# A change to a kernel

A Trainium2 kernel in raw Bass. Each change is traced through the code before it is run; then its result is given, and at the end why.

## The inputs

From the reference program:

~~~python
kernel_name = 'mk_seq_preln_d1_jaxref_r4_2e23f5'
_drawn_inputs = setup_inputs
def setup_inputs(seed: int=0):
    np.random.seed(seed)
    _w = jnp.asarray
    def _L0_attn_setup():
        import jax, jax.numpy as jnp
        import numpy as np
        B, T, D_MODEL, D_STATE = (8, 512, 256, 64)
        key = jax.random.key(seed)
        ks = jax.random.split(key, 10)
        def lecun(k, shape):
            fan_in = shape[0]
            return jax.random.normal(k, shape, dtype=jnp.float32) / jnp.sqrt(jnp.float32(fan_in))
        return {'x': jax.random.normal(ks[0], (B, T, D_MODEL), dtype=jnp.float32), 'W_in': lecun(ks[1], (D_MODEL, D_STATE)), 'b_in': jnp.zeros((D_STATE,), dtype=jnp.float32), 'W_gate': lecun(ks[2], (D_MODEL, D_MODEL)), 'b_gate': jnp.zeros((D_MODEL,), dtype=jnp.float32), 'W_out': lecun(ks[3], (D_MODEL, D_MODEL)), 'b_out': jnp.zeros((D_MODEL,), dtype=jnp.float32), 'A': lecun(ks[4], (D_STATE, D_STATE)) * 0.1, 'Bm': lecun(ks[5], (D_STATE, D_STATE)), 'C': lecun(ks[6], (D_MODEL, D_STATE)), 'D': lecun(ks[7], (D_MODEL, D_STATE))}
    _L0_attn_in = _L0_attn_setup()
    def _L0_ffn_setup():
        import jax, jax.numpy as jnp
        import numpy as np
        B, T, D, E = (4, 256, 256, 8)
        HD = 4 * D
        key = jax.random.key(seed)
        k1, k2, k3, k4 = jax.random.split(key, 4)
        std = 0.5 * D ** (-0.5)
        bound = 3.0 ** 0.5 * std
        x = jax.random.normal(k1, (B, T, D), dtype=jnp.float32)
        router_w = jax.random.normal(k2, (E, D), dtype=jnp.float32) * 0.02
        expert_fc = jax.random.uniform(k3, (E, D, HD), dtype=jnp.float32, minval=-bound, maxval=bound)
        expert_proj = jax.random.normal(k4, (E, D, HD), dtype=jnp.float32) * 0.02
        return {'x': x, 'router_w': router_w, 'expert_fc': expert_fc, 'expert_proj': expert_proj}
    _L0_ffn_in = _L0_ffn_setup()
    _d = {'L0_attn_x': _L0_attn_in['x'], 'L0_attn_W_in': _L0_attn_in['W_in'], 'L0_attn_b_in': _L0_attn_in['b_in'], 'L0_attn_W_gate': _L0_attn_in['W_gate'], 'L0_attn_b_gate': _L0_attn_in['b_gate'], 'L0_attn_W_out': _L0_attn_in['W_out'], 'L0_attn_b_out': _L0_attn_in['b_out'], 'L0_attn_A': _L0_attn_in['A'], 'L0_attn_Bm': _L0_attn_in['Bm'], 'L0_attn_C': _L0_attn_in['C'], 'L0_attn_D': _L0_attn_in['D'], 'L0_ffn_router_w': _L0_ffn_in['router_w'], 'L0_ffn_expert_fc': _L0_ffn_in['expert_fc'], 'L0_ffn_expert_proj': _L0_ffn_in['expert_proj']}
    _x0 = _d['L0_attn_x']
    _d['L0_attn_x'] = jax.random.normal(jax.random.fold_in(jax.random.key(seed), 1), (2, 2048, 256), dtype=_x0.dtype)
    del _x0
    return _d
def setup_inputs(seed=0):
    import zlib
    import numpy as np
    out = dict(_drawn_inputs(seed))
    spreads = {'L0_attn_b_in': (0.0, 0.1), 'L0_attn_b_gate': (0.0, 0.324), 'L0_attn_b_out': (0.0, 0.1)}
    factors = {}
    for name, (base, spread) in spreads.items():
        noise = np.random.default_rng([zlib.crc32(name.encode()), seed]).standard_normal(out[name].shape)
        drawn = base * np.exp(spread * noise) if base else spread * noise
        out[name] = jnp.asarray(drawn.astype(out[name].dtype))
    for name, factor in factors.items():
        out[name] = (out[name] * factor).astype(out[name].dtype)
    return out
~~~

## The kernel

This version passes the check below. Parts that the changes do not touch are left out, as marked.

~~~python
from contextlib import ExitStack
import concourse.bass as bass
from concourse import mybir
ALU = mybir.AluOpType
ACT = mybir.ActivationFunctionType
F32 = mybir.dt.float32
F32R = mybir.dt.float32r
I32 = mybir.dt.int32
# ... lines 9 to 19 stand in the diff
    NJ = P
    L = T // NJ
# ... lines 22 to 28 stand in the diff
    WC = KC * HD + HC * D
    EPS = 1e-5
# ... lines 31 to 34 left out
    with ExitStack() as ctx:
        def sem(name):
            return ctx.enter_context(nc.semaphore(name))
        def allocator(stack):
            def sb(name, shape, dt=F32):
                return stack.enter_context(nc.sbuf_tensor(name, shape, dt))
            return sb
        sb = allocator(ctx)
        rows = sb("rows", [P, NB, L, ROW])
# ... lines 44 to 47 left out
        ident = sb("ident", [P, P])
        ones = sb("ones", [P, P])
        tri = sb("tri", [P, P])
        eps_s = sb("eps_s", [P, 1])
# ... lines 52 to 54 left out
        prob = sb("prob", [P, NR, NE])
        pick = sb("pick", [P, NR, NE])
        onehot = sb("onehot", [P, NR, NE])
        count = [sb(f"count{n}", [P, NR, NE]) for n in range(2)]
# ... lines 59 to 64 stand in the diff
        base = sb("base", [P, NE])
        bounds = sb("bounds", [P, NE + 1], I32)
# ... lines 67 to 74 left out
        fetched = sb("fetched", [P, 2, ROW])
# ... lines 76 to 82 left out
        xe = gate_cols[:, 14 * TT:16 * TT].rearrange("p (h d) -> p h d", h=2)
        slot_v = gate_cols[:, 0:NR * NSLOT].rearrange("p (r s) -> p r s", r=NR)
        mixer = ExitStack()
        sb = allocator(mixer)
        hu = sb("hu", [P, L, BC])
# ... lines 88 to 117 stand in the diff
        var_sum = sb("var_sum", [P, L, NB])
        neg_mean = sb("neg_mean", [P, L, NB])
        var = sb("var", [P, L, NB])
        std = sb("std", [P, L, NB])
        rstd = sb("rstd", [P, L, NB])
# ... lines 123 to 128 left out
        sb = allocator(ctx)
        hid_h = sb("hid_h", [P, HC, TT], F32R)
        hid_l = sb("hid_l", [P, HC, TT], F32R)
        wh1 = sb("wh1", [P, WC], F32R)
        wl1 = sb("wl1", [P, WC], F32R)
# ... lines 134 to 143 stand in the diff
        s_const = sem("s_const")
        s_split = sem("s_split")
        s_pmm = sem("s_pmm")
# ... lines 147 to 152 stand in the diff
        s_xn = sem("s_xn")
        s_xt = sem("s_xt")
# ... lines 155 to 157 left out
        s_us = sem("s_us")
        s_g = sem("s_g")
        s_gs = sem("s_gs")
        s_e = sem("s_e")
# ... lines 162 to 171 left out
        s_x1 = sem("s_x1")
        s_bn = sem("s_bn")
        s_mv = sem("s_mv")
# ... lines 175 to 184 stand in the diff
        s_cnt = sem("s_cnt")
        s_hot = sem("s_hot")
# ... lines 187 to 204 left out
        s_res = sem("s_res")
        s_out = sem("s_out")
# ... lines 207 to 214 stand in the diff
                engine.wait_ge(s, value)
            engine.sem_inc(s_tick, 1)
        @block.sync
# ... lines 218 to 242 stand in the diff
            for q in range(4):
                sp.wait_ge(s_nm, (q + 1) * QI)
                sp.wait_ge(s_rc, (q + 1) * QI)
                sp.dma_start(scratch_rows[:, :, q * QI:(q + 1) * QI, :],
                             rows[:, :, q * QI:(q + 1) * QI, :]).then_inc(s_st, 16)
            with sp.Fori(0, NE - 1) as e:
                sp.wait_ge(s_wsd, e + 1)
# ... lines 250 to 255 left out
        def _(pool):
# ... lines 257 to 262 left out
            pool.wait_ge(s_const, 3)
            pool.tensor_copy(powers[:, L, :], ident[0:S, 0:S]).then_inc(s_const, 1)
            pool.memset(eps_s[:], EPS).then_inc(s_const, 1)
            pool.affine_select(out=tri[:], in_=ones[:], compare_op=ALU.is_gt, fill=0.0, base=0,
                               pattern=[[1, P]], channel_multiplier=-1).then_inc(s_const, 1)
            pool.iota(prefer[:], pattern=[[-1, NE]], base=NE, channel_multiplier=0,
                      allow_small_or_imprecise_dtypes=True).then_inc(s_const, 1)
            pool.iota(lane[:], pattern=[[1, P]], base=0, channel_multiplier=0,
# ... lines 271 to 282 stand in the diff
                    c = slice(n * HALF, (n + 1) * HALF)
                    pool.tensor_scalar(wh[par][:, c], wraw[:, c], 1.0, 0.0, ALU.mult, ALU.add).then_inc(s_wsh, 1)
            def low_weights(par, nth):
                pool.wait_ge(s_wsh, (nth + 1) * 2)
                c = slice(HALF, WC)
                pool.tensor_tensor(wl[par][:, c], wraw[:, c], wh[par][:, c].bitcast(F32),
                                   ALU.subtract).then_inc(s_wsp, 1)
            with pool.Fori(0, L) as i:
                pool.wait_ge(s_xn, i + 1)
                for b in range(NB):
# ... lines 293 to 298 stand in the diff
            pool.wait_ge(s_st, 16 * 4)
            pool.wait_ge(s_out, 32)
            def fetch(t):
                pool.tensor_copy(id_in[:], ids[:, bass.ds(t * 2, 2)]).then_inc(s_idc, 1)
# ... lines 303 to 348 left out
        def _(act):
            def copies(n, pairs):
                act.wait_ge(s_pmm, n)
                for dst, src in pairs:
                    last = act.copy(dst, src)
                last.then_inc(s_pcp, 1)
            for n, m in enumerate((1, 2, 4, 8)):
                new = bank[5][0:S, 0:m * S]
                pairs = [(powers[:, L - 2 * m:L - m, :].rearrange("p k s -> p (k s)"), new),
                         (pow_t[:, n, :], bank[2][0:S, 0:S])]
# ... lines 359 to 377 stand in the diff
                    act.wait_ge(s_g, i - 1)
                act.copy(xt_h[:, par, :, :].rearrange("p k c -> p (k c)"), bank[par][:, :]).then_inc(s_xth, 1)
            def block_a(i, par, free, more=True):
# ... lines 381 to 405 stand in the diff
                    act.copy(hu[0:S, bass.ds(i + 1, 1), 0:NJ].rearrange("p o c -> p (o c)"),
                             bank[2][0:S, 0:NJ]).then_inc(s_hs0, 1)
                if upto == 4 * L or 1 <= upto < L + 1:
                    act.wait_ge(s_mv, i)
                    if upto >= 3:
# ... lines 411 to 430 stand in the diff
                act.copy(xe_h[:].rearrange("p k c -> p (k c)"), bank[4][:, :]).then_inc(s_xeh, 1)
# ... lines 432 to 452 left out
        def _(pe):
            def three_pass(dst, lhs, rhs, start, stop):
                pe.matmul(dst, lhs[1], rhs[0], start=start, stop=False)
                pe.matmul(dst, lhs[0], rhs[1], start=False, stop=False)
                return pe.matmul(dst, lhs[0], rhs[0], start=False, stop=stop)
# ... lines 458 to 465 stand in the diff
                one(bank[5][0:S, 0:m * S], tr, powers[:, L - m:L, :].rearrange("p k s -> p (k s)"))
                one(bank[2][0:S, 0:S], powers[:, L - m, :], tr).then_inc(s_pmm, 1)
# ... lines 468 to 490 stand in the diff
                        last = pe.transpose(bank[par][:, k * BC + b * NJ:k * BC + (b + 1) * NJ],
                                            src[:, par, b, k * P:(k + 1) * P], ident[:])
                last.then_inc(done, 1)
            def turn_a(i, par, free):
                pe.wait_ge(s_xn, i + 1)
                if free:
                    pe.wait_ge(s_xtl, i - 1)
                turn(xn, par, s_xt)
            def block_a(i, par, nth):
                pe.wait_ge(s_xtl, i + 1)
# ... lines 501 to 508 stand in the diff
                for m in range(KC):
                    for k in range(KC):
                        w = (w_gate_h[:, k, m * P:(m + 1) * P], w_gate_l[:, k, m * P:(m + 1) * P])
                        last = three_pass(bank[3 + par][:, m * BC:(m + 1) * BC], w, xs(k), k == 0, k == KC - 1)
# ... lines 513 to 538 stand in the diff
            for r in range(4):
# ... lines 540 to 547 left out
            def block_b(i, par, upto=4 * L):
                live = lambda lo, hi: upto == 4 * L or lo <= upto < hi
# ... lines 550 to 569 left out
                if live(1, L + 1):
                    pe.wait_ge(s_yg, i)
                    if upto >= 2:
# ... lines 573 to 601 stand in the diff
            one(bank[0][:, 0:NE], tri[:], total)
            one(bank[1][:, 0:NE], ones[:], total).then_inc(s_cnt, 1)
            for r in range(NR):
                if r % (NR // 2) == 0:
                    pe.wait_ge(s_hot, 1 + r // (NR // 2))
# ... lines 607 to 619 left out
            with pe.Fori(0, NE // 2) as q:
                for par in range(2):
# ... lines 622 to 625 left out
                    with pe.Fori(first, end) as t:
# ... lines 627 to 651 left out
                            last = project(c)
# ... lines 653 to 682 stand in the diff
                for b in range(NB):
                    last = dve.tensor_scalar(xn[:, par, b, :],
                                             rows[:, b, bass.ds(i, 1), 0:D].rearrange("p o d -> p (o d)"),
                                             neg_mean[:, bass.ds(i, 1), b], rstd[:, bass.ds(i, 1), b],
                                             ALU.add, ALU.mult)
                last.then_inc(s_xn, 1)
            def low1(i, par):
                dve.wait_ge(s_xth, i + 1)
# ... lines 691 to 709 stand in the diff
            dve.tensor_copy(sums_t[:], bank67[:, :, 0:S]).then_inc(s_ecp, 1)
            for b in range(NB):
                dve.wait_ge(s_cmm, b + 1)
                dve.tensor_copy(carry[:, 0, b, :], bank[b][0:S, 0:NJ]).then_inc(s_ccp, 1)
# ... lines 714 to 736 left out
            def block_b(i, par, upto=4 * L):
                live = lambda lo, hi: upto == 4 * L or lo <= upto < hi
                if live(0, L - 1):
                    dve.wait_ge(s_h, i + 1)
                    dve.tensor_copy(hu[0:S, bass.ds(i + 1, 1), NJ:BC].rearrange("p o c -> p (o c)"),
                                    bank67[0:S, 1, 0:NJ]).then_inc(s_hs1, 1)
                if live(0, L):
# ... lines 744 to 746 left out
                    dve.tensor_tensor(yg[:, par, :, :], bank[3 + par][:, :].rearrange("p (m c) -> p m c", m=KC),
                                      gate[:, :, bass.ds(i, 1), :].rearrange("p m o c -> p m (o c)"),
# ... lines 749 to 770 stand in the diff
                                            rows[:, b, bass.ds(i - 1, 1), 0:D].rearrange("p o d -> p (o d)"))
                    last.then_inc(s_bn, 1)
                    wait_apart(dve, (s_bn, i))
                    for b in range(NB):
# ... lines 775 to 787 stand in the diff
                block_b(i, i % 2, i)
            chain = [0]
            def link(ins):
                chain[0] += 1
                ins.then_inc(s_rt, 1)
                dve.wait_ge(s_rt, chain[0])
            def over_e(v):
# ... lines 795 to 803 stand in the diff
            link(dve.tensor_reduce(rsum[:], prob[:], AX_X, ALU.add))
# ... lines 805 to 851 left out
            dve.tensor_scalar(ids[:], bank[2][:, 0:NSLOT], float(NTOK), None, ALU.add).then_inc(s_ids, 1)
            def prepare(t):
                dve.wait_ge(s_in, t * 32 + 32)
# ... lines 855 to 862 stand in the diff
                dve.tensor_tensor(xe_l[:].rearrange("p k c -> p (k c)"), bank[4][:, :],
                                  xe_h[:].rearrange("p k c -> p (k c)").bitcast(F32), ALU.subtract).then_inc(s_xel, 1)
# ... lines 865 to 910 left out
def kernel(**inputs):
# ... lines 912 to 915 left out
    g = {k: _np.asarray(v) for k, v in inputs.items()}
# ... lines 917 to 936 stand in the diff
    nc = _bacc.Bacc("TRN2", target_bir_lowering=False, num_devices=1)
    arrays, args = {}, []
    for name, a in lay.items():
        a = _np.ascontiguousarray(a)
        arrays[f"{name}_dram"] = a
        args.append(nc.dram_tensor(f"{name}_dram", a.shape, _mybir.dt.from_np(a.dtype), kind="ExternalInput").ap())
    nb, t, d = lay["x_in"].shape
    args.append(nc.dram_tensor("out_dram", (nb * t, d), _mybir.dt.float32, kind="ExternalOutput").ap())
# ... lines 945 to 947 left out
~~~

## The check

Each version is built for the chip and then run in the instruction-level simulator with its race detector on. The run must end, and the outputs must be finite and agree with the reference within bounds. A version can fail by a data race, a semaphore race, a deadlock, NaN or inf, wrong values, a read of memory that it has not written, or a refusal by the build. The simulator fills memory that was never written with NaN and refuses most reads of bytes that still belong to an earlier tile.

## Change 1, to the kernel above

~~~diff
--- before.py
+++ after.py
@@ -9,11 +9,10 @@
 U32 = mybir.dt.uint32
 AX_X = mybir.AxisListType.X
 P = 128
-def ssm_moe_kernel(nc, x, w_in, b_in, w_gate, b_gate, w_out, b_out, a_mat, ab_t, b_mat, c_t, d_t,
-                   router_t, fc, proj, out):
+def ssm_moe_kernel(nc, x, w_mix, w_gate, w_out, w_out_t, b_out, bias_cols, a_mat, ab, ab_t, cd_t, fc, proj, out):
     NB, T, D = x.shape
     S = a_mat.shape[0]
-    NE = router_t.shape[1]
+    NE = fc.shape[0]
     HD = fc.shape[3]
     KC = D // P
     HC = HD // P
@@ -22,7 +21,8 @@
     NR = NB * L
     NTOK = NB * T
     BC = NB * NJ
-    ROW = D + 2
+    CM, CS = D + NE, D + NE + 1
+    ROW = D + NE + 2
     TT = 2 * P
     NT = NTOK // TT + NE - 1
     NSLOT = 2 * (NT + 2)
@@ -59,6 +59,7 @@
         rmax = sb("rmax", [P, NR])
         rsum = sb("rsum", [P, NR])
         prefer = sb("prefer", [P, NE])
+        sums_r = sb("sums_r", [P, 2, NE])
         tiles_i = sb("tiles_i", [P, NE], I32)
         tiles = sb("tiles", [P, NE])
         ends = [sb(f"ends{n}", [P, NE]) for n in range(2)]
@@ -88,30 +89,29 @@
         xn = sb("xn", [P, 2, NB, D])
         xt_h = sb("xt_h", [P, 2, KC, BC], F32R)
         xt_l = sb("xt_l", [P, 2, KC, BC], F32R)
-        x2t = sb("x2t", [P, 2, KC, BC])
-        u_rows = sb("u_rows", [S, 2, BC])
+        mix = sb("mix", [P, 2, BC])
         yg = sb("yg", [P, 2, KC, BC])
-        w_in_s = sb("w_in_s", [P, KC, 2 * S])
-        w_in_h = sb("w_in_h", [P, KC, 2 * S], F32R)
-        w_in_l = sb("w_in_l", [P, KC, 2 * S], F32R)
+        w_mix_s = sb("w_mix_s", [P, KC, 2 * S])
+        w_mix_h = sb("w_mix_h", [P, KC, 2 * S], F32R)
+        w_mix_l = sb("w_mix_l", [P, KC, 2 * S], F32R)
         w_gate_s = sb("w_gate_s", [P, KC, D])
         w_gate_h = sb("w_gate_h", [P, KC, D], F32R)
         w_gate_l = sb("w_gate_l", [P, KC, D], F32R)
-        w_out_s = sb("w_out_s", [P, KC, D])
-        router_s = sb("router_s", [P, KC, NE])
-        b_in_s = sb("b_in_s", [P, 1])
-        b_gate_s = sb("b_gate_s", [P, KC])
+        w_ext = sb("w_ext", [P, KC, D + NE])
+        w_out_t_s = sb("w_out_t_s", [P, KC, D])
+        bias_s = sb("bias_s", [P, 1 + 2 * KC])
+        b_out_m = sb("b_out_m", [P, KC, P])
         b_out_s = sb("b_out_s", [P, D])
-        ab_t_s = sb("ab_t_s", [S, 2 * S])
-        c_t_s = sb("c_t_s", [S, D])
-        d_t_s = sb("d_t_s", [P, D])
+        ab_t_s = sb("ab_t_s", [P, 2 * S])
+        cd_t_s = sb("cd_t_s", [P, D])
         ycat = sb("ycat", [P, D])
         step_w = sb("step_w", [P, S])
         powers = sb("powers", [S, L + 1, S])
         pow_t = sb("pow_t", [S, 4, S])
         carry_w = sb("carry_w", [S, 10, S])
         carry_t = sb("carry_t", [S, 5, S])
-        chunk_w = sb("chunk_w", [S, L, S])
+        chunk_w = sb("chunk_w", [P, L, S])
+        router_term = sb("router_term", [P, NR, NE])
         stats = sb("stats", [P, L, NB, 6])
         mean_sum = sb("mean_sum", [P, L, NB])
         mean_dif = sb("mean_dif", [P, L, NB])
@@ -134,10 +134,13 @@
         wh, wl = [wh0, wh1], [wl0, wl1]
         lo_hot = wh1[:, 0:NR * P].rearrange("p (r c) -> p r c", r=NR)
         slot_r = wl1[:, 0:NR * NSLOT].rearrange("p (r s) -> p r s", r=NR)
-        bank = [ctx.enter_context(nc.psum_tensor(f"bank{n}", [P, 512], F32)) for n in range(6)]
+        bank01 = ctx.enter_context(nc.psum_tensor("bank01", [P, 2, 512], F32))
+        bank = [bank01[:, 0, :], bank01[:, 1, :]]
+        bank += [ctx.enter_context(nc.psum_tensor(f"bank{n}", [P, 512], F32)) for n in range(2, 6)]
         bank67 = ctx.enter_context(nc.psum_tensor("bank67", [P, 2, 512], F32))
         s_ab = sem("s_ab")
         s_x = [sem(f"s_xq{n}") for n in range(4)]
+        s_wa = sem("s_wa")
         s_wl = sem("s_wl")
         s_rawf = sem("s_rawf")
         s_rawp = sem("s_rawp")
@@ -147,6 +150,10 @@
         s_pcp = sem("s_pcp")
         s_yc = sem("s_yc")
         s_ycs = sem("s_ycs")
+        s_bm = sem("s_bm")
+        s_hu = sem("s_hu")
+        s_rx = sem("s_rx")
+        s_rp = sem("s_rp")
         s_bn0 = sem("s_bn0")
         s_stat = sem("s_stat")
         s_std = sem("s_std")
@@ -175,10 +182,6 @@
         s_nm = sem("s_nm")
         s_std2 = sem("s_std2")
         s_rc = sem("s_rc")
-        s_xn2 = sem("s_xn2")
-        s_xt2 = sem("s_xt2")
-        s_x2s = sem("s_x2s")
-        s_lg = sem("s_lg")
         s_st = sem("s_st")
         s_rt = sem("s_rt")
         s_exp = sem("s_exp")
@@ -207,8 +210,18 @@
         s_tick = sem("s_tick")
         block = ctx.enter_context(nc.Block())
         QI = L // 4
-        R_COUNT = 15
-        NWL = 16 * 13
+        EXP_COUNT = 5
+        R_COUNT = 18
+        ROUTER = rows[:, :, :, :].rearrange("p b i w -> p i b w")[:, :, :, D:D + NE]
+        NEG_MEAN2 = rows[:, :, :, :].rearrange("p b i w -> p i b w")[:, :, :, CM]
+        RSTD2 = rows[:, :, :, :].rearrange("p b i w -> p i b w")[:, :, :, CS]
+        def by_block(v):
+            return v.rearrange("p (i b) e -> p i b e", b=NB)
+        def all_e(v):
+            return v.unsqueeze(3).to_broadcast([P, L, NB, NE])
+        def all_rows(v):
+            return v.unsqueeze(1).unsqueeze(1).to_broadcast([P, L, NB, NE])
+        NWL = 16 * 5
         HALF = WC // 2
         def wait_apart(engine, *waits):
             for s, value in waits:
@@ -218,25 +231,21 @@
         def _(sp):
             sp.dma_start(ab_t_s[:], ab_t).then_inc(s_ab, 16)
             sp.dma_start(powers[:, L - 1, :], a_mat).then_inc(s_ab, 16)
-            for q in range(4):
+            def load_x(q):
                 for b in range(NB):
                     sp.dma_start(rows[:, b, q * QI:(q + 1) * QI, 0:D],
                                  x_rows[:, b, q * QI:(q + 1) * QI, :]).then_inc(s_x[q], 16)
-            for n in range(2):
-                sp.dma_start(w_in_s[:, :, n * S:(n + 1) * S],
-                             w_in.rearrange("(k p) s -> p k s", p=P)).then_inc(s_wl, 16)
-            sp.dma_start(w_gate_s[:], w_gate.rearrange("(k p) s -> p k s", p=P)).then_inc(s_wl, 16)
-            with nc.allow_non_contiguous_dma(reason="bias vectors"):
-                for n in range(2):
-                    sp.dma_start(b_in_s[n * S:(n + 1) * S, :],
-                                 b_in.rearrange("(p o) -> p o", o=1)).then_inc(s_wl, 16)
-                sp.dma_start(b_gate_s[:], b_gate.rearrange("(k p) -> p k", p=P)).then_inc(s_wl, 16)
-            sp.dma_start(c_t_s[:], c_t).then_inc(s_wl, 16)
-            sp.dma_start(d_t_s[S:2 * S, :], d_t).then_inc(s_wl, 16)
-            sp.dma_start(step_w[0:S, :], a_mat).then_inc(s_wl, 16)
-            sp.dma_start(step_w[S:2 * S, :], b_mat).then_inc(s_wl, 16)
-            sp.dma_start(w_out_s[:], w_out.rearrange("(k p) s -> p k s", p=P)).then_inc(s_wl, 16)
-            sp.dma_start(router_s[:], router_t.rearrange("(k p) s -> p k s", p=P)).then_inc(s_wl, 16)
+            load_x(0)
+            load_x(1)
+            sp.dma_start(w_mix_s[:], w_mix.rearrange("(k p) s -> p k s", p=P)).then_inc(s_wa, 16)
+            sp.dma_start(w_gate_s[:], w_gate.rearrange("(k p) s -> p k s", p=P)).then_inc(s_wa, 16)
+            sp.dma_start(bias_s[:], bias_cols).then_inc(s_wa, 16)
+            load_x(2)
+            load_x(3)
+            sp.dma_start(cd_t_s[:], cd_t).then_inc(s_wl, 16)
+            sp.dma_start(step_w[:], ab).then_inc(s_wl, 16)
+            sp.dma_start(w_ext[:, :, 0:D], w_out.rearrange("(k p) s -> p k s", p=P)).then_inc(s_wl, 16)
+            sp.dma_start(w_out_t_s[:], w_out_t.rearrange("(k p) s -> p k s", p=P)).then_inc(s_wl, 16)
             sp.dma_start(b_out_s[:], b_out.rearrange("(o d) -> o d", o=1).to_broadcast([P, D])).then_inc(s_wl, 16)
             sp.dma_start(wraw[:, 0:KC * HD], fc[0].rearrange("p k h -> p (k h)")).then_inc(s_rawf, 16)
             sp.dma_start(wraw[:, KC * HD:], proj[0].rearrange("p k d -> p (k d)")).then_inc(s_rawp, 16)
@@ -271,12 +280,14 @@
                       allow_small_or_imprecise_dtypes=True).then_inc(s_const, 1)
             pool.iota(token[:], pattern=[[1, L], [T, NB]], base=-NTOK, channel_multiplier=L,
                       allow_small_or_imprecise_dtypes=True).then_inc(s_const, 1)
-            pool.wait_ge(s_wl, NWL)
-            pool.tensor_scalar(w_in_h[:], w_in_s[:], 1.0, 0.0, ALU.mult, ALU.add).then_inc(s_split, 1)
+            pool.memset(chunk_w[0:S, :, :], 0.0).then_inc(s_const, 1)
+            pool.wait_ge(s_wa, 3 * 16)
+            pool.tensor_scalar(w_mix_h[:], w_mix_s[:], 1.0, 0.0, ALU.mult, ALU.add).then_inc(s_split, 1)
             pool.tensor_scalar(w_gate_h[:], w_gate_s[:], 1.0, 0.0, ALU.mult, ALU.add).then_inc(s_split, 1)
             pool.wait_ge(s_split, 2)
-            pool.tensor_tensor(w_in_l[:], w_in_s[:], w_in_h[:].bitcast(F32), ALU.subtract).then_inc(s_split, 1)
+            pool.tensor_tensor(w_mix_l[:], w_mix_s[:], w_mix_h[:].bitcast(F32), ALU.subtract).then_inc(s_split, 1)
             pool.tensor_tensor(w_gate_l[:], w_gate_s[:], w_gate_h[:].bitcast(F32), ALU.subtract).then_inc(s_split, 1)
+            pool.wait_ge(s_wl, NWL)
             def high_weights(par, nth):
                 for n, loaded in enumerate((s_rawf, s_rawp)):
                     wait_apart(pool, (loaded, (nth + 1) * 16))
@@ -293,6 +304,15 @@
                     row = rows[:, b, bass.ds(i, 1), 0:D].rearrange("p o d -> p (o d)")
                     last = pool.tensor_tensor(row, row, b_out_s[:], ALU.add)
                 last.then_inc(s_bias, 1)
+            pool.wait_ge(s_ycs, 1)
+            pool.wait_ge(s_rx, 1)
+            pool.tensor_tensor(by_block(router_term[:]), all_e(neg_mean[:]), all_rows(sums_r[:, 0, :]),
+                               ALU.mult).then_inc(s_rp, 1)
+            pool.tensor_tensor(ROUTER, ROUTER, all_e(std[:]), ALU.mult).then_inc(s_rp, 1)
+            pool.wait_ge(s_rp, 2)
+            pool.tensor_tensor(ROUTER, ROUTER, by_block(router_term[:]), ALU.subtract).then_inc(s_rp, 1)
+            pool.wait_ge(s_rp, 3)
+            pool.tensor_tensor(ROUTER, ROUTER, all_rows(sums_r[:, 1, :]), ALU.add).then_inc(s_rp, 1)
             high_weights(0, 0)
             low_weights(0, 0)
             pool.wait_ge(s_ids, 1)
@@ -359,19 +379,26 @@
                 if m == 8:
                     pairs.append((carry_w[:, 0, :], bank[5][0:S, 0:S]))
                 copies(n + 1, pairs)
-            copies(5, [(chunk_w[:, 0:8, :].rearrange("p k s -> p (k s)"), bank[0][0:S, :]),
-                       (chunk_w[:, 8:16, :].rearrange("p k s -> p (k s)"), bank[1][0:S, :])])
-            for r in range(3):
-                copies(6 + 2 * r, [(carry_w[:, 3 * r + 1, :], bank[5][0:S, 0:S]),
-                                   (carry_t[:, 2 * r, :], bank[2][0:S, 0:S])])
-                pairs = [(carry_w[:, 3 * r + 2:3 * r + 4, :].rearrange("p k s -> p (k s)"), bank[5][0:S, 0:2 * S])]
-                if r < 2:
-                    pairs.append((carry_t[:, 2 * r + 1, :], bank[2][0:S, 0:S]))
-                copies(7 + 2 * r, pairs)
+            def std1(half):
+                h = slice(half * L // 2, (half + 1) * L // 2)
+                act.wait_ge(s_stat, 7 * half + 6)
+                act.activation(std[:, h, :], var[:, h, :], ACT.Sqrt, bias=eps_s[:, 0:1]).then_inc(s_std, 1)
             act.wait_ge(s_const, 5)
-            act.wait_ge(s_stat, 6)
-            act.activation(std[:], var[:], ACT.Sqrt, bias=eps_s[:, 0:1]).then_inc(s_std, 1)
-            act.wait_ge(s_wl, NWL)
+            std1(0)
+            copies(5, [(chunk_w[S:2 * S, n * 8:(n + 1) * 8, :].rearrange("p k s -> p (k s)"),
+                        bank67[S:2 * S, n, :]) for n in range(2)])
+            act.wait_ge(s_wa, 3 * 16)
+            def carry_powers(n):
+                r = n // 2
+                if n % 2 == 0:
+                    copies(6 + n, [(carry_w[:, 3 * r + 1, :], bank[2][0:S, 0:S]),
+                                   (carry_t[:, 2 * r, :], bank[2][0:S, 2 * S:3 * S])])
+                else:
+                    pairs = [(carry_w[:, 3 * r + 2:3 * r + 4, :].rearrange("p k s -> p (k s)"),
+                              bank[2][0:S, 0:2 * S])]
+                    if r < 2:
+                        pairs.append((carry_t[:, 2 * r + 1, :], bank[2][0:S, 2 * S:3 * S]))
+                    copies(6 + n, pairs)
             def high1(i, par, free):
                 act.wait_ge(s_xt, i + 1)
                 if free:
@@ -381,25 +408,34 @@
                 act.wait_ge(s_u, i + 1)
                 if free:
                     act.wait_ge(s_e, i - 1)
-                act.activation(u_rows[:, par, :], bank[2][0:S, 0:BC], ACT.Identity, bias=b_in_s[0:S, 0:1])
-                act.activation(hu[S:2 * S, bass.ds(i, 1), :].rearrange("p o c -> p (o c)"), bank[2][S:2 * S, 0:BC],
-                               ACT.Identity, bias=b_in_s[S:2 * S, 0:1]).then_inc(s_us, 1)
+                    act.wait_ge(s_hu, i - 1)
+                act.activation(mix[:, par, :], bank[2][:, 0:BC], ACT.Identity, bias=bias_s[:, 0:1]).then_inc(s_us, 1)
                 if more:
                     high1(i + 1, 1 - par, free or par == 1)
                 act.wait_ge(s_g, i + 1)
                 for m in range(KC):
                     last = act.activation(gate[:, m, bass.ds(i, 1), :].rearrange("p o c -> p (o c)"),
                                           bank[3 + par][:, m * BC:(m + 1) * BC], ACT.Sigmoid,
-                                          bias=b_gate_s[:, m:m + 1])
+                                          bias=bias_s[:, 1 + m:2 + m])
                 last.then_inc(s_gs, 1)
             high1(0, 0, False)
-            block_a(0, 0, False)
-            block_a(1, 1, False)
-            with act.Fori(1, L // 2 - 1) as q:
+            for i in range(8):
+                block_a(i, i % 2, i >= 2)
+                if i < 6:
+                    carry_powers(i)
+                if i == 5:
+                    std1(1)
+            with act.Fori(4, L // 2 - 1) as q:
                 for par in range(2):
                     block_a(q * 2 + par, par, True)
             block_a(L - 2, 0, True)
             block_a(L - 1, 1, True, more=False)
+            act.wait_ge(s_e, L)
+            act.copy(ROUTER, bank[5][:, 0:NR * NE].rearrange("p (i b e) -> p i b e", b=NB, e=NE)).then_inc(s_rx, 1)
+            act.wait_ge(s_yc, 1)
+            act.copy(w_ext[:, :, D:D + NE], bank[3][:, D:D + KC * NE].rearrange("p (m e) -> p m e", e=NE))
+            act.copy(sums_r[:], bank[3][:, D + KC * NE:D + (KC + 2) * NE].rearrange("p (n e) -> p n e", e=NE))
+            act.copy(ycat[:], bank[3][:, 0:D]).then_inc(s_ycs, 1)
             def block_b(i, par, upto=4 * L):
                 if upto == 4 * L or upto < L - 1:
                     act.wait_ge(s_h, i + 1)
@@ -411,20 +447,14 @@
                         act.wait_ge(s_rc, i - 2)
                     act.activation(std2[:, 1 - par, :], mv2[:, 1 - par, :, 1], ACT.Sqrt,
                                    bias=eps_s[:, 0:1]).then_inc(s_std2, 1)
-                if upto == 4 * L or 3 <= upto < L + 3:
-                    act.wait_ge(s_xt2, i - 2)
-                    if upto >= 5:
-                        act.wait_ge(s_lg, i - 4)
-                    act.copy(x2t[:, 1 - par, :, :].rearrange("p k c -> p (k c)"),
-                             bank[1 - par][:, :]).then_inc(s_x2s, 1)
-            for i in range(6):
+            for i in range(4):
                 block_b(i, i % 2, i)
-            with act.Fori(3, L // 2 - 1) as q:
+            with act.Fori(2, L // 2 - 1) as q:
                 for par in range(2):
                     block_b(q * 2 + par, par)
-            for i in range(L - 2, L + 3):
+            for i in range(L - 2, L + 1):
                 block_b(i, i % 2, i)
-            act.wait_ge(s_rt, 2)
+            act.wait_ge(s_rt, EXP_COUNT)
             act.activation(prob[:], prob[:], ACT.Exp).then_inc(s_exp, 1)
             def high_x(t):
                 act.wait_ge(s_xet, t + 1)
@@ -458,8 +488,7 @@
             def one(dst, lhs, rhs):
                 return pe.matmul(dst, lhs, rhs, start=True, stop=True)
             pe.wait_ge(s_ab, 32)
-            at, bt = ab_t_s[:, 0:S], ab_t_s[:, S:2 * S]
-            tr = at
+            tr = ab_t_s[0:S, 0:S]
             for n, m in enumerate((1, 2, 4, 8)):
                 if n:
                     pe.wait_ge(s_pcp, n)
@@ -468,23 +497,25 @@
                 tr = pow_t[:, n, :]
             pe.wait_ge(s_pcp, 4)
             pe.wait_ge(s_const, 4)
-            one(bank[0][0:S, :], bt, powers[:, 1:9, :].rearrange("p k s -> p (k s)"))
-            one(bank[1][0:S, :], bt, powers[:, 9:17, :].rearrange("p k s -> p (k s)")).then_inc(s_pmm, 1)
-            for r in range(3):
-                b1, b2 = carry_w[:, 3 * r, :], carry_w[:, 3 * r + 1, :]
+            for n in range(2):
+                last = one(bank67[:, n, :], ab_t_s[0:S, :],
+                           powers[:, 1 + 8 * n:9 + 8 * n, :].rearrange("p k s -> p (k s)"))
+            last.then_inc(s_pmm, 1)
+            def carry_powers(n):
+                r = n // 2
+                tr = pow_t[:, 3, :] if r == 0 else carry_t[:, 2 * r - 1, :]
                 t2 = carry_t[:, 2 * r, :]
-                if r:
-                    pe.wait_ge(s_pcp, 5 + 2 * r)
-                one(bank[5][0:S, 0:S], tr, b1)
-                one(bank[2][0:S, 0:S], b1, tr).then_inc(s_pmm, 1)
-                pe.wait_ge(s_pcp, 6 + 2 * r)
-                last = one(bank[5][0:S, 0:2 * S], t2, carry_w[:, 3 * r:3 * r + 2, :].rearrange("p k s -> p (k s)"))
-                if r < 2:
-                    last = one(bank[2][0:S, 0:S], b2, t2)
-                    tr = carry_t[:, 2 * r + 1, :]
+                if n:
+                    pe.wait_ge(s_pcp, 5 + n)
+                if n % 2 == 0:
+                    one(bank[2][0:S, 0:S], tr, carry_w[:, 3 * r, :])
+                    last = one(bank[2][0:S, 2 * S:3 * S], carry_w[:, 3 * r, :], tr)
+                else:
+                    last = one(bank[2][0:S, 0:2 * S], t2,
+                               carry_w[:, 3 * r:3 * r + 2, :].rearrange("p k s -> p (k s)"))
+                    if r < 2:
+                        last = one(bank[2][0:S, 2 * S:3 * S], carry_w[:, 3 * r + 1, :], t2)
                 last.then_inc(s_pmm, 1)
-            pe.wait_ge(s_wl, NWL)
-            one(bank[3][:, 0:D], ab_t_s[:], c_t_s[:]).then_inc(s_yc, 1)
             def turn(src, par, done):
                 for k in range(KC):
                     for b in range(NB):
@@ -501,8 +532,10 @@
                 xs = lambda k: (xt_h[:, par, k, :], xt_l[:, par, k, :])
                 if nth:
                     pe.wait_ge(s_us, i)
+                if 1 <= nth <= 6:
+                    pe.wait_ge(s_pcp, 5 + nth)
                 for k in range(KC):
-                    last = three_pass(bank[2][:, 0:BC], (w_in_h[:, k, :], w_in_l[:, k, :]), xs(k), k == 0, k == KC - 1)
+                    last = three_pass(bank[2][:, 0:BC], (w_mix_h[:, k, :], w_mix_l[:, k, :]), xs(k), k == 0, k == KC - 1)
                 last.then_inc(s_u, 1)
                 if nth >= 2:
                     pe.wait_ge(s_gs, i - 1)
@@ -513,26 +546,44 @@
                 last.then_inc(s_g, 1)
                 pe.wait_ge(s_us, i + 1)
                 for b in range(NB):
-                    last = pe.matmul(bank67[:, b, 0:S], u_rows[:, par, b * NJ:(b + 1) * NJ],
+                    one(bank[5][:, bass.ds(i * (NB * NE) + b * NE, NE)],
+                        mix[0:NE, par, b * NJ:(b + 1) * NJ], ident[0:NE, 0:NE])
+                for b in range(NB):
+                    last = pe.matmul(bank67[:, b, 0:S], mix[:, par, b * NJ:(b + 1) * NJ],
                                      chunk_w[:, bass.ds(i, 1), :].rearrange("p o s -> p (o s)"),
                                      start=(nth == 0), stop=(nth == L - 1))
                 last.then_inc(s_e, 1)
             pe.wait_ge(s_split, 4)
-            pe.wait_ge(s_pcp, 11)
             turn_a(0, 0, False)
             turn_a(1, 1, False)
-            pe.wait_ge(s_ycs, 2)
-            block_a(0, 0, 0)
-            turn_a(2, 0, True)
-            block_a(1, 1, 1)
-            with pe.Fori(1, L // 2 - 1) as q:
+            pe.wait_ge(s_pcp, 5)
+            pe.wait_ge(s_const, 10)
+            for i in range(8):
+                if i:
+                    turn_a(i + 1, (i + 1) % 2, True)
+                block_a(i, i % 2, i)
+                if i < 6:
+                    carry_powers(i)
+            with pe.Fori(4, L // 2 - 1) as q:
                 for par in range(2):
                     i = q * 2 + par
                     turn_a(i + 1, 1 - par, True)
-                    block_a(i, par, 2)
+                    block_a(i, par, 7)
             turn_a(L - 1, 1, True)
             block_a(L - 2, 0, L - 2)
             block_a(L - 1, 1, L - 1)
+            pe.wait_ge(s_wl, NWL)
+            pe.wait_ge(s_gs, L)
+            pe.wait_ge(s_bm, 1)
+            router = [w_mix_s[:, k, 0:NE] for k in range(KC)]
+            one(bank[3][:, 0:D], ab_t_s[:], cd_t_s[:])
+            stationary = [[w_out_t_s[:, k, m * P:(m + 1) * P] for k in range(KC)] for m in range(KC)]
+            stationary += [[ones[:]] * KC, [b_out_m[:, k, :] for k in range(KC)]]
+            for n, lhs in enumerate(stationary):
+                for k in range(KC):
+                    last = pe.matmul(bank[3][:, D + n * NE:D + (n + 1) * NE], lhs[k], router[k],
+                                     start=(k == 0), stop=(k == KC - 1))
+            last.then_inc(s_yc, 1)
             pe.wait_ge(s_ecp, 1)
             for b in range(NB):
                 pe.transpose(bank[b][0:S, 0:NJ], sums_t[:, b, :], ident[:]).then_inc(s_cmm, 1)
@@ -573,29 +624,16 @@
                         pe.wait_ge(s_x1, i - 1)
                     for b in range(NB):
                         for m in range(KC):
-                            last = pe.matmul(bank[5][:, b * D:(b + 1) * D], yg[:, 1 - par, m, b * NJ:(b + 1) * NJ],
-                                             w_out_s[:, m, :], start=(m == 0), stop=(m == KC - 1))
+                            last = pe.matmul(bank01[:, b, 0:D + NE], yg[:, 1 - par, m, b * NJ:(b + 1) * NJ],
+                                             w_ext[:, m, :], start=(m == 0), stop=(m == KC - 1))
                     last.then_inc(s_o, 1)
-                if live(3, L + 3):
-                    pe.wait_ge(s_xn2, i - 2)
-                    if upto >= 5:
-                        pe.wait_ge(s_x2s, i - 4)
-                    turn(xn, 1 - par, s_xt2)
-                if live(4, L + 4):
-                    pe.wait_ge(s_x2s, i - 3)
-                    for b in range(NB):
-                        for k in range(KC):
-                            last = pe.matmul(bank67[:, 0, bass.ds(i * (NB * NE) + (b * NE - 4 * NB * NE), NE)],
-                                             x2t[:, par, k, b * NJ:(b + 1) * NJ], router_s[:, k, :],
-                                             start=(k == 0), stop=(k == KC - 1))
-                    last.then_inc(s_lg, 1)
-            pe.wait_ge(s_ycs, 2)
-            for i in range(6):
+            pe.wait_ge(s_ycs, 1)
+            for i in range(4):
                 block_b(i, i % 2, i)
-            with pe.Fori(3, L // 2 - 1) as q:
+            with pe.Fori(2, L // 2 - 1) as q:
                 for par in range(2):
                     block_b(q * 2 + par, par)
-            for i in range(L - 2, L + 4):
+            for i in range(L - 2, L + 1):
                 block_b(i, i % 2, i)
             pe.wait_ge(s_rt, R_COUNT)
             total = count[1][:, NR - 1, :]
@@ -653,30 +691,37 @@
                         last.then_inc(s_pj, 1)
         @block.vector
         def _(dve):
-            for q in range(4):
+            def statistics(i):
+                for b in range(NB):
+                    last = dve.bn_stats(stats[:, bass.ds(i, 1), b, :].rearrange("p o s -> p (o s)"),
+                                        rows[:, b, bass.ds(i, 1), 0:D].rearrange("p o d -> p (o d)"))
+                last.then_inc(s_bn0, 1)
+            def variance(half):
+                h = slice(half * L // 2, (half + 1) * L // 2)
+                st, done = stats[:, h, :, :], 7 * half
+                dve.wait_ge(s_bn0, (half + 1) * L // 2)
+                dve.tensor_tensor(mean_sum[:, h, :], st[:, :, :, 1], st[:, :, :, 4], ALU.add).then_inc(s_stat, 1)
+                dve.tensor_tensor(mean_dif[:, h, :], st[:, :, :, 1], st[:, :, :, 4], ALU.subtract).then_inc(s_stat, 1)
+                dve.tensor_tensor(var_sum[:, h, :], st[:, :, :, 2], st[:, :, :, 5], ALU.add).then_inc(s_stat, 1)
+                dve.wait_ge(s_stat, done + 3)
+                dve.tensor_scalar(neg_mean[:, h, :], mean_sum[:, h, :], -0.5, None, ALU.mult).then_inc(s_stat, 1)
+                dve.scalar_tensor_tensor(out=mean_dif[:, h, :], in0=mean_dif[:, h, :], scalar=0.25,
+                                         in1=mean_dif[:, h, :], op0=ALU.mult, op1=ALU.mult).then_inc(s_stat, 1)
+                dve.wait_ge(s_stat, done + 5)
+                dve.scalar_tensor_tensor(out=var[:, h, :], in0=var_sum[:, h, :], scalar=1.0 / D,
+                                         in1=mean_dif[:, h, :], op0=ALU.mult, op1=ALU.add).then_inc(s_stat, 1)
+            def inverse(half):
+                h = slice(half * L // 2, (half + 1) * L // 2)
+                dve.wait_ge(s_std, half + 1)
+                dve.reciprocal(rstd[:, h, :], std[:, h, :]).then_inc(s_stat, 1)
+                dve.wait_ge(s_stat, 7 * half + 7)
+            for q in range(2):
                 dve.wait_ge(s_x[q], 16 * NB)
-                with dve.Fori(q * QI, (q + 1) * QI) as i:
-                    for b in range(NB):
-                        last = dve.bn_stats(stats[:, bass.ds(i, 1), b, :].rearrange("p o s -> p (o s)"),
-                                            rows[:, b, bass.ds(i, 1), 0:D].rearrange("p o d -> p (o d)"))
-                    last.then_inc(s_bn0, 1)
-            dve.wait_ge(s_bn0, L)
-            dve.tensor_tensor(mean_sum[:], stats[:, :, :, 1], stats[:, :, :, 4], ALU.add).then_inc(s_stat, 1)
-            dve.tensor_tensor(mean_dif[:], stats[:, :, :, 1], stats[:, :, :, 4], ALU.subtract).then_inc(s_stat, 1)
-            dve.tensor_tensor(var_sum[:], stats[:, :, :, 2], stats[:, :, :, 5], ALU.add).then_inc(s_stat, 1)
-            dve.wait_ge(s_stat, 3)
-            dve.tensor_scalar(neg_mean[:], mean_sum[:], -0.5, None, ALU.mult).then_inc(s_stat, 1)
-            dve.scalar_tensor_tensor(out=mean_dif[:], in0=mean_dif[:], scalar=0.25, in1=mean_dif[:],
-                                     op0=ALU.mult, op1=ALU.mult).then_inc(s_stat, 1)
-            dve.wait_ge(s_stat, 5)
-            dve.scalar_tensor_tensor(out=var[:], in0=var_sum[:], scalar=1.0 / D, in1=mean_dif[:],
-                                     op0=ALU.mult, op1=ALU.add).then_inc(s_stat, 1)
-            dve.wait_ge(s_std, 1)
-            dve.reciprocal(rstd[:], std[:]).then_inc(s_stat, 1)
-            dve.wait_ge(s_yc, 1)
-            dve.tensor_copy(ycat[0:S, :], bank[3][0:S, 0:D]).then_inc(s_ycs, 1)
-            dve.tensor_tensor(ycat[S:2 * S, :], bank[3][S:2 * S, 0:D], d_t_s[S:2 * S, :], ALU.add).then_inc(s_ycs, 1)
-            dve.wait_ge(s_stat, 7)
+                with dve.Fori(q * QI // 2, (q + 1) * QI // 2) as n:
+                    statistics(n * 2)
+                    statistics(n * 2 + 1)
+            variance(0)
+            inverse(0)
             def norm1(i, par, free):
                 if free:
                     dve.wait_ge(s_xt, i - 1)
@@ -691,19 +736,41 @@
                 dve.tensor_tensor(xt_l[:, par, :, :].rearrange("p k c -> p (k c)"), bank[par][:, :],
                                   xt_h[:, par, :, :].rearrange("p k c -> p (k c)").bitcast(F32),
                                   ALU.subtract).then_inc(s_xtl, 1)
+            def place_u(i, par):
+                dve.wait_ge(s_us, i + 1)
+                dve.tensor_copy(hu[S:2 * S, bass.ds(i, 1), :].rearrange("p o c -> p (o c)"),
+                                mix[S:2 * S, par, :]).then_inc(s_hu, 1)
             norm1(0, 0, False)
             norm1(1, 1, False)
             low1(0, 0)
-            norm1(2, 0, True)
-            low1(1, 1)
-            with dve.Fori(1, L // 2 - 1) as q:
+            for i in range(1, 8):
+                norm1(i + 1, (i + 1) % 2, True)
+                low1(i, i % 2)
+                place_u(i - 1, (i - 1) % 2)
+                if i <= 4:
+                    if i % 2:
+                        dve.wait_ge(s_x[2 + i // 2], 16 * NB)
+                    statistics(L // 2 + 2 * i - 2)
+                    statistics(L // 2 + 2 * i - 1)
+                elif i == 5:
+                    variance(1)
+                elif i == 6:
+                    inverse(1)
+            with dve.Fori(4, L // 2 - 1) as q:
                 for par in range(2):
                     i = q * 2 + par
                     norm1(i + 1, 1 - par, True)
                     low1(i, par)
+                    place_u(i - 1, 1 - par)
             norm1(L - 1, 1, True)
             low1(L - 2, 0)
+            place_u(L - 3, 1)
             low1(L - 1, 1)
+            place_u(L - 2, 0)
+            for k in range(KC):
+                last = dve.tensor_scalar(b_out_m[:, k, :], ones[:], bias_s[:, 1 + KC + k:2 + KC + k], None, ALU.mult)
+            last.then_inc(s_bm, 1)
+            place_u(L - 1, 1)
             dve.memset(hu[0:S, 0, 0:1], 0.0)
             dve.memset(hu[0:S, 0, NJ:NJ + 1], 0.0)
             dve.wait_ge(s_e, L)
@@ -749,22 +816,15 @@
                                       ALU.mult).then_inc(s_yg, 1)
                 if live(2, L + 2):
                     dve.wait_ge(s_std2, i - 1)
-                    dve.reciprocal(rows[:, :, bass.ds(i - 2, 1), D + 1].rearrange("p b o -> p (b o)"),
+                    dve.reciprocal(rows[:, :, bass.ds(i - 2, 1), CS].rearrange("p b o -> p (b o)"),
                                    std2[:, par, :]).then_inc(s_rc, 1)
-                    dve.wait_ge(s_rc, i - 1)
-                    if upto >= 4:
-                        dve.wait_ge(s_xt2, i - 3)
-                    for b in range(NB):
-                        row = rows[:, b, bass.ds(i - 2, 1), :].rearrange("p o w -> p (o w)")
-                        last = dve.tensor_scalar(xn[:, par, b, :], row[:, 0:D], row[:, D:D + 1],
-                                                 row[:, D + 1:D + 2], ALU.add, ALU.mult)
-                    last.then_inc(s_xn2, 1)
                 if live(1, L + 1):
                     dve.wait_ge(s_o, i)
                     dve.wait_ge(s_bias, i)
-                    x1 = rows[:, :, bass.ds(i - 1, 1), 0:D].rearrange("p b o d -> p b (o d)")
-                    dve.tensor_tensor(x1, bank[5][:, :].rearrange("p (b d) -> p b d", b=NB), x1,
-                                      ALU.add).then_inc(s_x1, 1)
+                    if upto == 1:
+                        dve.wait_ge(s_rp, 4)
+                    x1 = rows[:, :, bass.ds(i - 1, 1), 0:CM].rearrange("p b o d -> p b (o d)")
+                    dve.tensor_tensor(x1, bank01[:, :, 0:CM], x1, ALU.add).then_inc(s_x1, 1)
                     wait_apart(dve, (s_x1, i))
                     for b in range(NB):
                         last = dve.bn_stats(stats2[:, 1 - par, b, :],
@@ -775,13 +835,13 @@
                         last = dve.bn_aggr(mv2[:, 1 - par, b, :], stats2[:, 1 - par, b, :])
                     last.then_inc(s_mv, 1)
                     dve.wait_ge(s_mv, i)
-                    dve.tensor_scalar(rows[:, :, bass.ds(i - 1, 1), D].rearrange("p b o -> p (b o)"),
+                    dve.tensor_scalar(rows[:, :, bass.ds(i - 1, 1), CM].rearrange("p b o -> p (b o)"),
                                       mv2[:, 1 - par, :, 0], -1.0, None, ALU.mult).then_inc(s_nm, 1)
-            for i in range(6):
+            for i in range(4):
                 block_b(i, i % 2, i)
                 if i == 0:
                     low_weights(0, 0)
-            with dve.Fori(3, L // 2 - 1) as q:
+            with dve.Fori(2, L // 2 - 1) as q:
                 for par in range(2):
                     block_b(q * 2 + par, par)
             for i in range(L - 2, L + 2):
@@ -795,9 +855,14 @@
                 return v.unsqueeze(2).to_broadcast([P, NR, NE])
             def over_r(v):
                 return v.unsqueeze(1).to_broadcast([P, NR, NE])
-            dve.wait_ge(s_lg, L)
+            dve.wait_ge(s_nm, L)
+            dve.wait_ge(s_rc, L)
+            dve.wait_ge(s_x1, L)
             dve.wait_ge(s_const, 9)
-            logits = bank67[:, 0, 0:NR * NE].rearrange("p (r e) -> p r e", e=NE)
+            logits = pick[:]
+            link(dve.tensor_tensor(by_block(onehot[:]), all_e(NEG_MEAN2), all_rows(sums_r[:, 0, :]), ALU.mult))
+            link(dve.tensor_tensor(by_block(prob[:]), ROUTER, by_block(onehot[:]), ALU.add))
+            link(dve.tensor_tensor(by_block(logits), by_block(prob[:]), all_e(RSTD2), ALU.mult))
             link(dve.tensor_reduce(rmax[:], logits, AX_X, ALU.max))
             link(dve.tensor_tensor(prob[:], logits, over_e(rmax[:]), ALU.subtract))
             dve.wait_ge(s_exp, 1)
@@ -855,8 +920,8 @@
                 dve.tensor_copy(kept[:, bass.ds(t % 2, 1), :, :].rearrange("p o h d -> p (o h) d"),
                                 fetched[:, :, 0:D])
                 for h in range(2):
-                    last = dve.tensor_scalar(xe[:, h, :], fetched[:, h, 0:D], fetched[:, h, D:D + 1],
-                                             fetched[:, h, D + 1:D + 2], ALU.add, ALU.mult)
+                    last = dve.tensor_scalar(xe[:, h, :], fetched[:, h, 0:D], fetched[:, h, CM:CM + 1],
+                                             fetched[:, h, CS:CS + 1], ALU.add, ALU.mult)
                 last.then_inc(s_xe, 1)
             def low_x(t):
                 dve.wait_ge(s_xeh, t + 1)
@@ -917,20 +982,24 @@
     fc = g["L0_ffn_expert_fc"]
     pj = g["L0_ffn_expert_proj"]
     ne, d, hd = fc.shape
+    w_in, router = g["L0_attn_W_in"], g["L0_ffn_router_w"]
+    state = w_in.shape[1]
+    gap = _np.zeros((d, state - ne), w_in.dtype)
+    b_in, b_gate, b_out = (g["L0_attn_" + n] for n in ("b_in", "b_gate", "b_out"))
     lay = {
         "x_in": g["L0_attn_x"],
-        "w_in": g["L0_attn_W_in"],
-        "b_in": g["L0_attn_b_in"],
+        "w_mix": _np.concatenate([router.T, gap, w_in], axis=1),
         "w_gate": g["L0_attn_W_gate"],
-        "b_gate": g["L0_attn_b_gate"],
         "w_out": g["L0_attn_W_out"],
-        "b_out": g["L0_attn_b_out"],
+        "w_out_t": g["L0_attn_W_out"].T,
+        "b_out": b_out,
+        "bias_cols": _np.concatenate([_np.concatenate([_np.zeros_like(b_in), b_in])[:, None],
+                                      b_gate.reshape(-1, P).T, b_out.reshape(-1, P).T], axis=1),
         "a_mat": g["L0_attn_A"],
-        "ab_t": _np.concatenate([g["L0_attn_A"].T, g["L0_attn_Bm"].T], axis=1),
-        "b_mat": g["L0_attn_Bm"],
-        "c_t": g["L0_attn_C"].T,
-        "d_t": g["L0_attn_D"].T,
-        "router_t": g["L0_ffn_router_w"].T,
+        "ab": _np.concatenate([g["L0_attn_A"], g["L0_attn_Bm"]], axis=0),
+        "ab_t": _np.block([[g["L0_attn_A"].T, g["L0_attn_Bm"].T],
+                           [_np.zeros((state, state), w_in.dtype), _np.eye(state, dtype=w_in.dtype)]]),
+        "cd_t": _np.concatenate([g["L0_attn_C"].T, g["L0_attn_D"].T], axis=0),
         "fc": fc.reshape(ne, d // P, P, hd).transpose(0, 2, 1, 3),
         "proj": pj.transpose(0, 2, 1).reshape(ne, hd // P, P, d).transpose(0, 2, 1, 3),
     }
~~~

### Trace

1. Hunks in order.
 - Signature and `lay`: new operands `w_mix`, `w_out_t`, `bias_cols`, `ab`, `cd_t`, and new contents for `ab_t`. `ROW` becomes D+NE+2 = 266, `CM` = 264, `CS` = 265.
 - SBUF: `mix` replaces `u_rows`; `x2t` and `router_s` go; `w_ext`, `w_out_t_s`, `b_out_m`, `router_term`, `sums_r` come; `chunk_w` widens to 128 partitions.
 - PSUM: banks 0 and 1 become `bank01`.
 - Semaphores: `s_wa`, `s_bm`, `s_hu`, `s_rx`, `s_rp` added; `s_xn2`, `s_xt2`, `s_x2s`, `s_lg` removed. `R_COUNT` 18, `EXP_COUNT` 5, `NWL` 80.
 - SP reorders loads. Pool adds a memset and four router operations.
 - ACT and PE interleave carry powers with `block_a`. DVE splits statistics into halves and adds `place_u`. `block_b` loses the second norm and the logits stages; logits are formed on DVE.

2. Arguments. `lay` runs x_in, w_mix, w_gate, w_out, w_out_t, b_out, bias_cols, a_mat, ab, ab_t, cd_t, fc, proj, and the signature has that order with `out` last. `w_mix` is 8+56+64 = 128 columns. `bias_cols` is 1+2+2 = 5 columns, matching `1 + 2 * KC`. `s_wl` gets 5 loads = 80 and `s_wa` gets 3 = 48. All match.

3. Algebra. `ab_t_s.T` is [[A,0],[B,I]], so the product with [C.T; D.T] is [A·C.T; B·C.T + D.T], the former `ycat`. Chunk products land in rows 64–127 of `bank67` as B·power, and ACT copies just those rows. Rows 0–63 of `chunk_w` are zeroed by Pool and `mix` rows 8–63 come from zero weights and bias, so the E sum is unchanged. For the router, x = xn·std − neg_mean, and Pool forms ROUTER·std − neg_mean·sum + b_out·router. `w_ext` adds y·(W_out·router), and DVE ends with (ROUTER + neg_mean2·sum)·rstd2. The signs agree.

4. `s_const`. Three come before `wait_ge(s_const, 3)`, then powers 4, eps 5, tri 6, prefer 7, lane 8, token 9, memset 10. PE waits 10 before the first chunk use; DVE's 9 stays right.

5. Statistics, L = 16, QI = 4. Two loops cover rows 0–3 and 4–7, so `s_bn0` = 8 for `variance(0)`. At i = 1..4, rows 8..15 are read, with waits on `s_x[2]` at i = 1 and `s_x[3]` at i = 3. `s_stat` runs 1–6, 7, then 8–13, 14. ACT waits 6 and 13; DVE waits 3, 5, 7, 10, 12, 14. Can Pool add the bias to a row before its statistics are read? Row 8 needs `s_xn` ≥ 9, and `norm1(8)` at i = 7 follows `variance(1)`. Rows 0–7 are read before `norm1(0)`.

6. Does `inverse(1)` hang? At i = 6 it waits `s_std` 2 from ACT after `block_a(5)` and `carry_powers(5)`. ACT there needs `s_xt` 7, so `s_xn` 7, which `norm1(6)` gives at DVE i = 5; it needs `s_hu` 4, given by `place_u(3)` at i = 4; and `s_stat` 13, given at i = 5. Nothing requires DVE i = 6.

7. Bank 2 now has two users. PE `block_a(n)` ends after `wait_ge(s_us, i + 1)`, so ACT has read u before `carry_powers(n)` writes. The next block waits `s_pcp` 5+nth: 6 at nth = 1, which is carry power 0 copied, and 11 at nth = 6, which is carry power 5. `s_pmm` is 5 after the chunk product, then 6+n, equal to ACT's waits. Transpose operand `tr` is `pow_t[:, 3]`, then `carry_t[1]`, `carry_t[3]`, as formerly.

8. `mix` reuse. ACT at i ≥ 2 waits `s_e` i−1 and `s_hu` i−1, covering PE's and DVE's reads of slot i−2. DVE places 0..6, then 7..12 in the loop, then 13, 14, 15; parity at i = 8 is `place_u(7, 1)`. PE later reads `hu` behind `s_ecp`, incremented after all of these.

9. PSUM bits. Bank 5 takes 32 groups of 8 columns, each with `start=True`. The Trainium skill's PSUM page says `first_mm` clears bits, not data, so earlier columns keep values and no group accumulates. Bank 3 has groups of two passes issued one after another, up to column 288; each second pass adds onto its own set bits. `bank67` starts once per bank at nth = 0, after `s_pcp` 5. Output 0:264 fits one bank for each b.

10. Bank 3 build: PE waits `s_gs` 16, `s_bm` 1, `s_wl` 80. DVE reads `bias_s` with no `s_wa` wait; is that a race? ACT passed `wait_ge(s_wa, 3 * 16)` before any `s_us`, and DVE waited on `s_us`. Ordered. The `w_ext` tail, `sums_r` and `ycat` are ACT writes in FIFO order ending in `s_ycs`, which PE and Pool wait for.

11. `bank01` in `block_b`. PE writes at i = 1 after `s_yg` 1, which DVE increments after its carry work, and later waits `s_x1` i−1. DVE's read waits `s_o`. The first x1 over columns 256..263 waits `s_rp` 4; Pool reaches 4 from `s_rx` and `s_ycs`, neither depending on DVE's `block_b`. Pool chains router_term and ROUTER with waits 2 and 3.

12. Removed second norm. `std2` is rewritten behind `s_rc` i−2. `mv2` is rewritten at i after DVE's `s_std2` ≥ i−1 wait. `wait_ge(s_rc, L)`, `s_nm` and `s_x1` stand before logits. Trips: ACT and PE 0–3, 4–13, 14–16; DVE to 17, giving `s_rc` 16.

13. Links: three added, so 2→5 and 15→18. `pick` holds the logits; its later use lies in omitted lines. The rearranged operands have three free dims, as by_block gives [P, 16, 2, 8], and all start at partition 0.

14. The carry rounds on PE (lines 540–547) are left out. ACT now reads banks 5 and 3 near that time, and the banks those rounds use are not printed.

15. Space. Persistent, in the printed lines: +1024 (rows) +64 +64. Mixer: −4096 −64 −1024 +64 +8 +2048 +1024 +1024 = −1016. By the printed lines the peak in the mixer grows by 136 bytes before alignment; the total cannot be formed.

16. Weighing: no printed line gives a fault. The riskiest new access is bank 2 shared between u and the carry powers, closed by `if 1 <= nth <= 6: pe.wait_ge(s_pcp, 5 + nth)`. The remaining doubt is the unprinted carry rounds and the later use of `pick`. The forecast is that the version passes.

Verdict before the run: it passes the check (chance of passing: 80 in 100).

### Result

The version passed the check.

## Why change 1 passed

A near version failed with a data race:

~~~text
PsumBankConflict: PSUM bank conflict (core 0): PE WRITE(bank3) and the earlier PE WRITE(bank3) both use PSUM bank 3, partitions 0-31, and nothing orders them: the earlier instruction is PE instruction #438 and engine PE is only synchronized with PE instructions through #433. PSUM collision: two Tensor Engine matmuls from different row tiles (stationary operands at SBUF partitions 0 and 64, tiling mode 64x128) write the same PSUM bank quadrant (partitions 0-127 and 0-127) without ordering. The PE array runs different row tiles of one tiling mode concurrently; on trn2 this is NRT error 1004 (PSUM_COLLISION) at 4 or more fp32 columns per matmul and silently wrong sums at 1-2 columns.
[cut]
~~~

From that version to this one:

~~~diff
--- before.py
+++ after.py
@@ -103,5 +103,5 @@
         b_out_m = sb("b_out_m", [P, KC, P])
         b_out_s = sb("b_out_s", [P, D])
-        ab_t_s = sb("ab_t_s", [S, 2 * S])
+        ab_t_s = sb("ab_t_s", [P, 2 * S])
         cd_t_s = sb("cd_t_s", [P, D])
         ycat = sb("ycat", [P, D])
@@ -489,5 +489,5 @@
                 return pe.matmul(dst, lhs, rhs, start=True, stop=True)
             pe.wait_ge(s_ab, 32)
-            tr = ab_t_s[:, 0:S]
+            tr = ab_t_s[0:S, 0:S]
             for n, m in enumerate((1, 2, 4, 8)):
                 if n:
@@ -499,5 +499,5 @@
             pe.wait_ge(s_const, 4)
             for n in range(2):
-                last = one(bank67[:, n, :], ab_t_s[:],
+                last = one(bank67[:, n, :], ab_t_s[0:S, :],
                            powers[:, 1 + 8 * n:9 + 8 * n, :].rearrange("p k s -> p (k s)"))
             last.then_inc(s_pmm, 1)
@@ -577,6 +577,5 @@
             pe.wait_ge(s_bm, 1)
             router = [w_mix_s[:, k, 0:NE] for k in range(KC)]
-            pe.matmul(bank[3][:, 0:D], ab_t_s[:], cd_t_s[0:S, :], start=True, stop=False)
-            pe.matmul(bank[3][:, 0:D], ident[S:2 * S, :], cd_t_s[S:2 * S, :], start=False, stop=True)
+            one(bank[3][:, 0:D], ab_t_s[:], cd_t_s[:])
             stationary = [[w_out_t_s[:, k, m * P:(m + 1) * P] for k in range(KC)] for m in range(KC)]
             stationary += [[ones[:]] * KC, [b_out_m[:, k, :] for k in range(KC)]]
@@ -999,5 +998,6 @@
         "a_mat": g["L0_attn_A"],
         "ab": _np.concatenate([g["L0_attn_A"], g["L0_attn_Bm"]], axis=0),
-        "ab_t": _np.concatenate([g["L0_attn_A"].T, g["L0_attn_Bm"].T], axis=1),
+        "ab_t": _np.block([[g["L0_attn_A"].T, g["L0_attn_Bm"].T],
+                           [_np.zeros((state, state), w_in.dtype), _np.eye(state, dtype=w_in.dtype)]]),
         "cd_t": _np.concatenate([g["L0_attn_C"].T, g["L0_attn_D"].T], axis=0),
         "fc": fc.reshape(ne, d // P, P, hd).transpose(0, 2, 1, 3),
~~~

The most fragile place is the output-weight product in bank 3. It adds two terms, one per 64-row half of `cd_t_s`. This version forms it in one matmul, `one(bank[3][:, 0:D], ab_t_s[:], cd_t_s[:])`. The lower rows of `ab_t` hold zero and identity, so the single 128-row contraction yields A·C.T above and B·C.T + D.T below. The following stationaries (`w_out_t_s`, `ones`, `b_out_m`) also span all 128 partitions.

The near version used two matmuls on `bank[3][:, 0:D]`: `ab_t_s[:]`, then only 64 rows at partition 0, and `ident[S:2 * S, :]`, at partition 64. That matches the message: stationary operands at partitions 0 and 64, tiling mode 64x128, both writing bank 3. The message numbers only the earlier write of the pair, #438 (#433 is how far PE is synchronized), and names no source line, but the start partitions, the 64-row mode and the bank match these two matmuls, and the repair removes the one at partition 64.

The deciding rule is in both the message and the Trainium skill's PSUM page: TensorE writes from different row tiles of one tiling mode may not hit one bank and quadrant unordered. Queue order does not suffice. The kernel before the change avoided it: it issued one 64-row matmul there and added `d_t_s` on DVE.

The earlier uses now slice `ab_t_s[0:S, ...]`, so their contraction stays at 64 rows.

The trace in hindsight. The forecast was right. Step 3 came nearest: it proved the single product's algebra, but neither it nor steps 9 and 10 asked which row tiles write bank 3, so the risk that broke the near version was never closed.

Steps 13 and 14 left the later use of `pick` and the unprinted carry rounds open. The pass settles both for the simulator; no chip run is shown.

To carry over. When a change merges or splits matmuls that accumulate in one PSUM bank, compare the start partition and row count of each stationary operand: two 64-row halves at partitions 0 and 64 are different row tiles and need ordering, while one 128-row contraction does not.
